# A change to a kernel

A Trainium2 kernel in Tile. Each change is traced through the code before it is run; then its result is given, and at the end why.

## The inputs

From the reference program:

~~~python
kernel_name = 'mk_perceiver_d1_seqx_r4_b5f8c8'
~~~

The reference program's inputs, by name, type and shape:

~~~text
x: float32 [64, 32, 256]
ctx_768: float32 [64, 257, 192]
L0_xattn_Wq: float32 [256, 256]
L0_xattn_bq: float32 [256]
L0_xattn_Wk: float32 [192, 256]
L0_xattn_bk: float32 [256]
L0_xattn_Wv: float32 [192, 256]
L0_xattn_bv: float32 [256]
L0_xattn_Wo: float32 [256, 256]
L0_xattn_bo: float32 [256]
L0_attn_W: float32 [256, 256]
L0_attn_proj: float32 [256]
L0_attn_concat_w: float32 [256, 512]
L0_attn_concat_b: float32 [256]
L0_ffn_Wg: float32 [8, 256]
L0_ffn_W1: float32 [8, 1024, 256]
L0_ffn_b1: float32 [8, 1024]
L0_ffn_Wo: float32 [256, 512]
L0_ffn_bo: float32 [256]
~~~

## The kernel

This version passes the check below. Parts that the changes do not touch are left out, as marked.

~~~python
from contextlib import ExitStack
import concourse.bass as bass
import concourse.tile as tile
from concourse.bass import ds
from concourse import mybir
from concourse.masks import make_identity
from concourse._compat import with_exitstack
F32 = mybir.dt.float32
F32R = mybir.dt.float32r
I32 = mybir.dt.int32
AF = mybir.ActivationFunctionType
ALU = mybir.AluOpType
AX = mybir.AxisListType
PSUM = bass.MemoryType.PSUM
DRAM = bass.MemoryType.DRAM
NK = 257
MS = {mybir.EngineType.PE, mybir.EngineType.Pool}
ORDER = [(w[0], int(w[1:-1]), int(w[-1])) for w in
         "L00 N00 T-10 L01 K20 F00 L02 K21 F01 O-10 T-11 L03 V10 O-11 V11".split()]
KP = 258
FT, FW = 3, 4
PREP = 12
W1AT = {b: [i for i in range(32) if 6 + i * 7 // 4 == b] for b in range(64)}
GRP = [(0, 1), (1, 3), (4, 4), (8, 4), (12, 4)]
CLAMP = 10000.0
EPS = 1e-5
def f32(ap):
    return ap.bitcast(F32)
def stage1(tc, C, x, ctxT, ctl, wq, wk, wv, wvt, wo, bq, bk, bv, bo, w1t, x1d, NB, prep):
    nc = tc.nc
    V, S, G, T = nc.vector, nc.scalar, nc.gpsimd, nc.tensor
    ident, mask4 = C["ident"], C["mask4"]
    NT = NB // 4
    with ExitStack() as ctx:
        wp = ctx.enter_context(tc.tile_pool(name="s1w", bufs=1))
        cx = ctx.enter_context(tc.tile_pool(name="s1c", bufs=2))
        p2 = ctx.enter_context(tc.tile_pool(name="s1b", bufs=2))
        p3 = ctx.enter_context(tc.tile_pool(name="s1d", bufs=3))
        qp = ctx.enter_context(tc.tile_pool(name="s1q", bufs=2))
        dp = ctx.enter_context(tc.tile_pool(name="s1dr", bufs=1, space=DRAM))
        psL = ctx.enter_context(tc.tile_pool(name="psL", bufs=3, space=PSUM))
        psK = ctx.enter_context(tc.tile_pool(name="psK", bufs=2, space=PSUM))
        psP = ctx.enter_context(tc.tile_pool(name="psP", bufs=2, space=PSUM))
        psO = ctx.enter_context(tc.tile_pool(name="psO", bufs=1, space=PSUM))
        W = {}
        def raw512():
            return wp.tile([128, 512], F32, name="w1r", bufs=3)
        def load_w(nm, src):
            r = raw512().rearrange("p (c n) -> p c n", c=2)
            nc.sync.dma_start(r, src.rearrange("(c p) n -> p c n", p=128))
            h = wp.tile([128, 2, 256], F32R, name=nm + "h")
            l = wp.tile([128, 2, 256], F32R, name=nm + "l")
            def split():
                V.tensor_copy(h, r)
                V.tensor_tensor(l, r, f32(h), ALU.subtract)
            W[nm] = h, l
            return r, split
        ct = wp.tile([128, 2, NB], F32, name="ct")
        ktail = wp.tile([128, NB, 2, 2, 2], F32R, name="ktail")
        LO, HI = slice(0, 64), slice(64, 128)
        bqs = wp.tile([128, 2], F32, name="bqs")
        bks = wp.tile([128, 2], F32, name="bks")
        def last_keys(w):
            ps = psK.tile([128, 512], F32, name="kv")
            for c in range(2):
                cs, d = slice(c * 128, c * 128 + 128), slice(c * NB, c * NB + NB)
                T.matmul(ps[:, d], w[:, 0, cs], ct[:, 0], start=True, stop=False)
                T.matmul(ps[:, d], w[0:64, 1, cs], ct[0:64, 1], start=False, stop=True)
            for c in range(2):
                for o, (r, n) in enumerate(((LO, HI), (HI, LO))):
                    src = ps[:, c * NB:c * NB + NB].unsqueeze(2)
                    S.activation(ktail[r, :, c, o], src[r].broadcast_to([64, NB, 2]), AF.Identity, bias=bks[r, c:c + 1])
                    V.scalar_tensor_tensor(ktail[n, :, c, o], src[r].broadcast_to([64, NB, 2]), bks[r, c:c + 1],
                                           f32(ktail[r, :, c, o]), ALU.add, ALU.subtract)
        def load_o():
            Wo = W["o"] = [wp.tile([128, 4, 256], F32R, name="wo" + k) for k in "hl"]
            for i in range(2):
                r = raw512().rearrange("p (c n) -> p c n", c=2)
                d = slice(2 * i, 2 * i + 2)
                nc.sync.dma_start(r, wo[:, d])
                V.tensor_copy(Wo[0][:, d], r)
                V.tensor_tensor(Wo[1][:, d], r, f32(Wo[0][:, d]), ALU.subtract)
            bvc = wp.tile([128, 4], F32R, name="bvc")
            bvf = wp.tile([128, 4], F32, name="bvf")
            nc.scalar.dma_start(bvf, bv)
            V.tensor_copy(bvc, bvf)
            V.tensor_tensor(bvc[64:128], bvf[64:128], f32(bvc[64:128]), ALU.subtract)
            bob = C["bob"]
            nc.scalar.dma_start(bob, bo.rearrange("(o n) -> o n", o=1).broadcast_to([128, 256]))
            bb = psK.tile([128, 512], F32, name="kv")
# ... lines 91 to 97 left out
            vps = psK.tile([128, 512], F32, name="kv")
# ... lines 99 to 103 left out
        vtd = dp.tile([4, NB, 64], F32, name="vtd")
        vtl = {}
        def load_tail(i):
            t = wp.tile([128, 8, 4, 16], F32, name="vtail", bufs=2)
            for h in range(4):
                nc.scalar.dma_start(t[32 * h:32 * h + 32],
                                    vtd[h:h + 1, 8 * i:8 * i + 8].rearrange("o b (g d) -> o b g d", g=4)
                                    .broadcast_to([32, 8, 4, 16]))
            vtl[i] = t
        nm = wp.tile([128, NB, 4], F32, name="nm")
        sums = wp.tile([128, NB, 4], F32, name="sums")
        vts_ = [wp.tile([128, 2, 4, 65], F32, name=f"vsb{i}") for i in range(3)]
        for t in vts_:
            G.memset(t[:, :, :, 64:65], 1.0)
        mh = wp.tile([128, 1], F32, name="mh")
        G.memset(mh, -0.5)
        xt, qd, qq, ln = {}, {}, {}, {}
        def load_x(gi):
            t0, nt = GRP[gi]
            xx = cx.tile([128, 4, 256], F32, name="xx", bufs=3)
            nc.sync.dma_start(xx[:, 0:nt], x[t0 * 128:(t0 + nt) * 128].rearrange("(t p) c -> p t c", p=128))
            for t in range(nt):
                xt[t0 + t] = xx[:, t]
        def lnq(gi, step):
            t0, nt = GRP[gi]
            n = nt * 128
            if step == 0:
                mv = p2.tile([128, 4, 2], F32, name="mv")
                for t in range(nt):
                    st = p2.tile([128, 6], F32, name="st")
                    V.bn_stats(st, xt[t0 + t])
                    V.bn_aggr(mv[:, t, :], st)
                rs, tmp, ve = (p2.tile([128, 4], F32, name=k)[:, 0:nt] for k in ("rs", "tmp", "ve"))
# ... lines 137 to 143 left out
                for t in range(nt):
                    xn = p2.tile([128, 256], F32, name="xn", bufs=4)
                    V.tensor_scalar(xn, xt[t0 + t], mv[:, t, 0:1], rs[:, t:t + 1], ALU.subtract, ALU.mult)
                    ln["xn"].append(xn)
            elif step in (1, 2):
                c = step - 1
                pss = psK.tile([128, 512], F32, name="kv")
                for t in range(nt):
                    T.transpose(pss[:, t * 128:(t + 1) * 128], ln["xn"][t][:, c * 128:(c + 1) * 128], ident)
                h, l = (p2.tile([128, 512], F32R, name=f"xnT{c}{k}", bufs=1)[:, 0:n] for k in range(2))
# ... lines 154 to 156 left out
            else:
                m = step - 3
                pq = psK.tile([128, 512], F32, name="kv")
# ... lines 160 to 164 left out
                qf = p2.tile([128, 512], F32, name="qf")
                S.activation(qf[:, 0:n], pq[:, 0:n], AF.Identity, bias=bqs[:, m:m + 1], scale=0.25)
                ql = qp.tile([128, 512], F32, name=f"ql{m}")
                qe = [qp.tile([128, 512], F32R, name=f"qe{m}{o}") for o in range(2)]
# ... lines 169 to 173 left out
        def qblock(b):
            gi = max(g for g, (t0, nt) in enumerate(GRP) if 4 * t0 <= b)
            o = (b - 4 * GRP[gi][0]) * 32
            dst = [[qp.tile([128, 2, 4, 32], F32R, name=f"qd{c}{k}") for c in range(2)] for k in range(3)]
            for m in range(2):
                for k in range(3):
                    q = qq[gi, m][k][:, o:o + 64].rearrange("p (b o q) -> p b o q", b=2, o=1)
                    G.tensor_tensor(dst[k][m], q.broadcast_to([128, 2, 4, 32]),
                                    mask4.rearrange("p (o h u) -> p o h u", o=1, u=1).broadcast_to([128, 2, 4, 32]), ALU.mult)
            for i in range(2):
                qd[b + i] = [[dst[k][c][:, i].rearrange("p h q -> p (h q)") for c in range(2)] for k in range(3)]
        raw, ch = {}, {}
        def load(b2):
            r = cx.tile([128, 2, 2, KP], F32, name="r", bufs=3)
            nc.sync.dma_start(r, ctxT[:, 2 * b2:2 * b2 + 2].rearrange("(c p) b k -> p c b k", p=128))
            raw[b2] = r
        def ctxsplit(b2):
            r = raw.pop(b2)
            t1 = cx.tile([128, 2, KP], F32R, name="t1")
            t2 = cx.tile([128, 2, KP], F32R, name="t2")
            t3 = cx.tile([128, 2, KP], F32R, name="t3")
            V.tensor_copy(t1, r[:, 0])
            S.copy(t3, r[:, 1])
            G.tensor_tensor(t2, r[:, 0], f32(t1), ALU.subtract)
            G.tensor_tensor(t3[64:128], r[64:128, 1], f32(t3[64:128]), ALU.subtract)
            ch[b2] = (t1, t2, t3)
        kk, kps = {}, {}
        def kproj(b, c):
            t1, t2, t3 = (t[:, b % 2, :] for t in ch[b // 2])
            if c == 0:
                kk[b] = p2.tile([128, 2, 2, KP], F32R, name="ks", bufs=KS_BUFS)
                kps[b] = psK.tile([128, 512], F32, name="kv")
            w1, w2 = ([p[:, c2] for p in W["wk"]] for c2 in range(2))
            cs = slice(c * 128, c * 128 + 128)
            pc = kps[b][:, c * 256:c * 256 + 256]
            for i, (w, t) in enumerate(((w1[0], t1), (w1[1], t1), (w1[0], t2), (w2[0], t3), (w2[1], t3))):
                T.matmul(pc, w[:, cs], t[:, 0:256], start=i == 0, stop=i == 4)
            if c == 1:
                kevac(b)
        def kevac(b):
            ks = kk[b]
            if b > 0:
                ktcopy(b)
            kf = p2.tile([128, 2, 256], F32, name="kf")
            for c in range(2):
                S.activation(kf[:, c], kps[b][:, c * 256:c * 256 + 256], AF.Identity, bias=bks[:, c:c + 1])
            for o, (r, n) in enumerate(((LO, HI), (HI, LO))):
                V.tensor_copy(ks[r, :, o, 0:256], kf[r])
                KL[o].tensor_tensor(ks[n, :, o, 0:256], kf[r], f32(ks[r, :, o, 0:256]), ALU.subtract)
        def ktcopy(b):
            G.tensor_copy(kk[b][:, :, :, 256:258], f32(ktail[:, b]))
        vv, vps = {}, {}
        def vproj(b, kt):
            t1, t2, t3 = (t[:, b % 2, :] for t in ch[b // 2])
            w1, w2 = ([p[:, c2] for p in W["wv"]] for c2 in range(2))
            if kt == 0:
                vps[b] = psK.tile([128, 512], F32, name="kv")
# ... lines 231 to 239 left out
        def logits(b, g):
            if g == 0:
                pp[b] = p2.tile([128, 4, NK], F32, name="P")
            ks, qd_ = kk[b], qd[b]
            c, o = g // 2, g % 2
            r = slice(o * 64, o * 64 + 64)
            L = psL.tile([128, 512], F32, name="L")
            T.matmul(L[:, 0:KP], qd_[o][c], ks[:, c, o], start=True, stop=False)
            T.matmul(L[:, 0:KP], qd_[2][c][r], ks[r, c, o], start=False, stop=True)
            V.tensor_reduce(nm[:, b, g:g + 1], L[:, 0:NK], AX.X, ALU.max, negate=True)
            last["exp"] = S.activation(pp[b][:, g], L[:, 0:NK], AF.Exp, bias=nm[:, b, g:g + 1])
        oq, pts = {}, {}
        def pvT(b, g2):
            pt = psP.tile([128, 4, 128], F32, name="PT")
            for j in range(4):
                T.transpose(pt[:, j], pp[b][:, 2 * g2 + j // 2, (j % 2) * 128:(j % 2) * 128 + 128], ident)
            ps = p3.tile([128, 4, 128], F32, name="PTs")
            EV[g2](ps, pt)
            pts[b, g2] = ps
        def pvO(b, g2):
            v = vv[b]
            i4 = b % 4
            if g2 == 0:
                if i4 == 0:
                    oq["O", b // 4] = p2.tile([128, 4, 4, 16], F32, name="Ob")
                    oq["t", b // 4] = p2.tile([128, 4, 4], F32, name="tb")
                oq["po"] = psO.tile([128, 4, 65], F32, name="O")
            po = oq["po"]
            ps = pts.pop((b, g2))
            for j in range(4):
                g = 2 * g2 + j // 2
                T.matmul(po[:, g], ps[:, j], v[:, j % 2, g], start=j % 2 == 0, stop=j % 2 == 1)
            if g2 == 1:
                G.tensor_copy(oq["t", b // 4][:, i4], pp[b][:, :, 256])
                V.tensor_copy(sums[:, b], po[:, :, 64])
                for h in range(4):
                    r = slice(32 * h, 32 * h + 32)
                    S.copy(oq["O", b // 4][r, i4], po[r, :, 16 * h:16 * h + 16])
        fin = {}
        def finish(t4):
            O, s, t = oq["O", t4], sums[:, 4 * t4:4 * t4 + 4], oq["t", t4]
            if t4 % 2 == 0 and t4 // 2 + 1 < NB // 8:
                load_tail(t4 // 2 + 1)
            xx = xt.pop(t4)
            G.tensor_tensor(xx, xx, C["bob"], ALU.add)
            rec = p2.tile([128, 4, 4], F32, name="rec")
            G.tensor_tensor(s, s, t, ALU.add)
            V.reciprocal(rec, s)
            tv = p2.tile([128, 4, 4, 16], F32, name="tv")
            G.tensor_tensor(tv, vtl[t4 // 2][:, 4 * (t4 % 2):4 * (t4 % 2) + 4], t.unsqueeze(3).broadcast_to([128, 4, 4, 16]), ALU.mult)
            G.tensor_tensor(O, O, tv, ALU.add)
            On = p2.tile([128, 4, 2, 64], F32, name="On")
# ... lines 292 to 295 left out
        def finishT(t4):
            On, xx = fin[t4]
            pt = psP.tile([128, 4, 128], F32, name="PT")
            for i in range(4):
                T.transpose(pt[:, i], On[:, i].rearrange("p a b -> p (a b)"), ident)
            ot = p2.tile([128, 4, 4, 32], F32R, name="ot")
            pv_ = pt.rearrange("p b (h q) -> p h b q", h=4)
            S.copy(ot, pv_)
            V.tensor_tensor(ot[64:128], pv_[64:128], f32(ot[64:128]), ALU.subtract)
            fin[t4] = (ot, xx)
        def finishW(t4):
            ot, xx = fin.pop(t4)
            done.add(t4)
            pxv = psK.tile([128, 512], F32, name="kv")[:, 0:256]
            for h in range(4):
                lt = ot[:, h].rearrange("p b q -> p (b q)")
                T.matmul(pxv, lt, W["o"][0][:, h], start=h == 0, stop=False)
                T.matmul(pxv, lt, W["o"][1][:, h], start=False, stop=h == 3)
            xo = p2.tile([128, 256], F32, name="xo")
            V.tensor_tensor(xo, pxv, xx, ALU.add)
            nc.sync.dma_start(x1d[t4 * 128:(t4 + 1) * 128], xo)
        def plain():
            fl = p2.tile([128, 2], F32, name="fl")
            V.tensor_reduce(fl[:, 0:1], sums, AX.XY, ALU.add)
            V.tensor_reduce(fl[:, 1:2], nm, AX.XY, ALU.max, apply_absolute_value=True)
            ok = p2.tile([128, 2], F32, name="ok")
            V.tensor_tensor(ok[:, 0:1], fl[:, 0:1], fl[:, 0:1], ALU.is_equal)
            V.tensor_scalar(ok[:, 1:2], fl[:, 1:2], 0.9 * CLAMP, None, ALU.is_lt)
            pf = psK.tile([128, 512], F32, name="kv")
            T.matmul(pf[0:1, 0:2], C["one"], ok, start=True, stop=True)
            V.tensor_reduce(C["nok"], pf[0:1, 0:2], AX.X, ALU.add)
            V.tensor_copy(C["noki"], C["nok"])
        EV = (V.tensor_copy, S.copy)
        KL = (V, V)
        KS_BUFS = 3
        NB2 = NB // 2
        fill = fill_rows(tc, wp, C)
        w1 = split_w1(tc, C, wp, w1t)
        load_x(0)
        load(0)
        rk, split_k = load_w("wk", wk)
        nc.scalar.dma_start(bks, bk)
# ... lines 338 to 352 left out
        rv, split_v = load_w("wv", wv)
        load(1)
        lnq(0, 3)
        lnq(0, 4)
# ... lines 357 to 363 left out
        kproj(1, 1)
        load(2)
        lnq(1, 1)
        lnq(1, 2)
# ... lines 368 to 372 left out
        for b in range(NB + 1):
            if b % 2 == 0 and b // 2 + 3 < NB2:
                load(b // 2 + 3)
            if 4 <= b < NB:
                fill(b - 4, last["exp"])
                if b + 5 > NB:
                    fill(b - 4 + NB - 4, last["exp"])
                if b + 1 == NB:
                    fill(NB, last["exp"])
            for i in W1AT.get(b, ()):
                w1(i)
# ... lines 384 to 397 left out
            for op, d, i in ORDER:
# ... lines 399 to 404 left out
                elif op == "F":
                    f = (fT, fW)[i]
                    if f is not None:
                        (finishT, finishW)[i](f)
                elif 0 <= n < NB and not (n == 0 and op in "KV"):
                    {"L": logits, "K": kproj, "V": vproj, "T": pvT, "O": pvO}[op](n, i)
            if b >= 1 and b % 4 == 0:
                if b == NB:
                    plain()
                finish(b // 4 - 1)
                if b == NB:
                    for f in range(NB // 4 - 2, NB // 4):
                        if f not in done:
                            finishT(f)
                            finishW(f)
        ms.close()
def general(tc, C, x, ctxT, wq, wk, wv, wvt, wo, bq, bk, x1d):
    nc = tc.nc
    V, S, G, T = nc.vector, nc.scalar, nc.gpsimd, nc.tensor
    n = nc.values_load(C["noki"][0:1, 0:1], min_val=0, max_val=256)
    with tc.If(n < 256):
        with ExitStack() as ctx:
            p = ctx.enter_context(tc.tile_pool(name="ge", bufs=1))
            ps = ctx.enter_context(tc.tile_pool(name="gep", bufs=1, space=PSUM))
            w = {}
            for nm, src, k in (("q", wq, 128), ("k", wk, 64), ("v", wv, 64)):
                w[nm] = p.tile([128, 2, 256], F32, name="w" + nm)
                nc.sync.dma_start(w[nm][:, 0], src[0:128])
                nc.sync.dma_start(w[nm][0:k, 1], src[128:128 + k])
            wos = p.tile([64, 4, 256], F32, name="wos")
            nc.sync.dma_start(wos, wo[0:64])
            bqt = p.tile([16, 2, 8], F32, name="bqt")
            nc.sync.dma_start(bqt, bq.rearrange("(e d) c -> d c e", d=16))
            V.tensor_scalar(bqt, bqt, 0.25, None, ALU.mult)
            bkt = p.tile([16, 2, 8], F32, name="bkt")
            nc.sync.dma_start(bkt, bk.rearrange("(e d) c -> d c e", d=16))
            mh = p.tile([32, 1], F32, name="mh")
            G.memset(mh, -0.5)
            ok = p.tile([128, 1], F32, name="ok")
            G.memset(ok, 1.0)
            with tc.For_i(0, 64) as b:
                xx = p.tile([32, 256], F32, name="xx")
                nc.sync.dma_start(xx, x.rearrange("(b q) c -> b q c", q=32)[ds(b, 1)].rearrange("o q c -> (o q) c"))
                ct = p.tile([128, 2, KP], F32, name="ct")
                nc.sync.dma_start(ct[:, 0], ctxT[0:128, ds(b, 1)].rearrange("p o k -> p (o k)"))
                nc.sync.dma_start(ct[0:64, 1], ctxT[128:192, ds(b, 1)].rearrange("p o k -> p (o k)"))
                st = p.tile([32, 6], F32, name="st")
                V.bn_stats(st, xx)
                mv = p.tile([32, 2], F32, name="mv")
                V.bn_aggr(mv, st)
                rs = p.tile([32, 1], F32, name="rs")
                rstd(nc, p, rs, mv[:, 1:2], mh, "g")
                xn = p.tile([32, 256], F32, name="xn")
                V.tensor_scalar(xn, xx, mv[:, 0:1], rs, ALU.subtract, ALU.mult)
                pt = ps.tile([128, 3, 128], F32, name="pt")
                for c in range(2):
                    T.transpose(pt[:, c, 0:32], xn[:, c * 128:c * 128 + 128], C["ident"][0:32, 0:32])
                xnT = p.tile([128, 2, 32], F32, name="xnT")
                V.tensor_copy(xnT, pt[:, 0:2, 0:32])
                v = p.tile([128, 3, 256], F32, name="v")
                for kt, k in enumerate((128, 128, 1)):
                    pv = ps.tile([128, 256], F32, name="pv")
# ... lines 467 to 470 left out
                O = p.tile([128, 4, 16], F32, name="O")
                for g in range(4):
                    L = ps.tile([128, 512], F32, name="L")
                    for h in range(4):
                        hs = slice((4 * g + h) * 16, (4 * g + h) * 16 + 16)
                        hc = slice(4 * g + h, 4 * g + h + 1)
                        pq = ps.tile([16, 512], F32, name="pq")
                        T.matmul(pq[:, 0:32], w["q"][:, 0, hs], xnT[:, 0], start=True, stop=False)
                        T.matmul(pq[:, 0:32], w["q"][:, 1, hs], xnT[:, 1], start=False, stop=True)
                        q = p.tile([16, 32], F32, name="q")
                        S.activation(q, pq[:, 0:32], AF.Identity, bias=bqt.rearrange("d c e -> d (c e)")[:, hc], scale=0.25)
                        pk = ps.tile([16, 512], F32, name="pk")
                        T.matmul(pk[:, 0:NK], w["k"][:, 0, hs], ct[:, 0, 0:NK], start=True, stop=False)
                        T.matmul(pk[:, 0:NK], w["k"][0:64, 1, hs], ct[0:64, 1, 0:NK], start=False, stop=True)
                        k = p.tile([16, KP], F32, name="k")
                        S.activation(k[:, 0:NK], pk[:, 0:NK], AF.Identity, bias=bkt.rearrange("d c e -> d (c e)")[:, hc])
                        T.matmul(L[32 * h:32 * h + 32, 0:NK], q, k[:, 0:NK], start=True, stop=True)
                    Ls = p.tile([128, NK], F32, name="Ls")
                    V.tensor_copy(Ls, L[:, 0:NK])
                    eq = p.tile([128, NK], F32, name="eq")
                    V.tensor_tensor(eq, Ls, Ls, ALU.is_equal)
                    e1 = p.tile([128, 1], F32, name="e1")
# ... lines 493 to 495 left out
                    m = p.tile([128, 1], F32, name="m")
                    V.tensor_reduce(m, Ls, AX.X, ALU.max, negate=True)
                    P = p.tile([128, NK], F32, name="P")
                    sm = p.tile([128, 1], F32, name="sm")
# ... lines 500 to 503 left out
                    PT = p.tile([128, 3, 128], F32, name="PT")
                    V.tensor_copy(PT[:, 0:2], pt[:, 0:2])
                    V.tensor_copy(PT[0:1, 2], pt[0:1, 2])
                    po = ps.tile([128, 64], F32, name="po")
# ... lines 508 to 513 left out
                OT = p.tile([64, 128], F32, name="OT")
                V.tensor_copy(OT, pt[0:64, 0])
                px = ps.tile([32, 256], F32, name="px")
# ... lines 517 to 521 left out
            pn = ps.tile([1, 1], F32, name="pn")
# ... lines 523 to 525 left out
def uniform(tc, C, x, ctxT, wvt, wo, x1d):
    nc = tc.nc
    V, T = nc.vector, nc.tensor
    n = nc.values_load(C["noki"][0:1, 0:1], min_val=0, max_val=256)
    with tc.If(n < 128):
        with ExitStack() as ctx:
            p = ctx.enter_context(tc.tile_pool(name="un", bufs=1))
            p2 = ctx.enter_context(tc.tile_pool(name="un2", bufs=2))
            ps = ctx.enter_context(tc.tile_pool(name="unp", bufs=1, space=PSUM))
            dr = ctx.enter_context(tc.tile_pool(name="und", bufs=1, space=DRAM))
            mean = p.tile([128, 2, 64], F32, name="mean")
            w = p.tile([128, 2, 256], F32, name="w")
            wos = p.tile([64, 4, 256], F32, name="wos")
            nc.sync.dma_start(wos, wo[0:64])
            pm = ps.tile([64, 256], F32, name="pm")
            for c, k in ((0, 128), (1, 64)):
                nc.sync.dma_start(w[0:k, c], wvt[c * 128:c * 128 + k])
                for i in range(4):
                    t = p2.tile([128, 16, KP], F32, name="t")
# ... lines 545 to 548 left out
            v = p.tile([64, 256], F32, name="v")
            V.tensor_copy(v, pm)
            pt = ps.tile([64, 4, 64], F32, name="pt")
            for h in range(4):
                T.transpose(pt[:, h], v[:, h * 64:h * 64 + 64], C["ident"][0:64, 0:64])
            vt = p.tile([64, 4, 64], F32, name="vt")
            V.tensor_copy(vt, pt)
            po = ps.tile([64, 256], F32, name="po")
            for h in range(4):
                T.matmul(po, vt[:, h], wos[:, h], start=h == 0, stop=h == 3)
            r = p.tile([64, 256], F32, name="r")
            V.tensor_tensor(r, po, C["bob"][0:64], ALU.add)
            rd = dr.tile([64, 256], F32, name="rd")
            nc.sync.dma_start(rd, r)
            for i in range(16):
                xx = p2.tile([128, 256], F32, name="xx")
                rr = p2.tile([128, 256], F32, name="rr")
# ... lines 566 to 570 left out
def consts(tc, pool):
    nc = tc.nc
    ident = pool.tile([128, 128], F32, name="ident")
    make_identity(nc, ident)
    mask4 = pool.tile([128, 4], F32, name="mask4")
    nc.vector.tensor_reduce(mask4, ident.rearrange("p (s h d) -> p h s d", s=2, h=4), AX.XY, ALU.add)
    one = pool.tile([128, 1], F32, name="one")
    nc.gpsimd.memset(one, 1.0)
    bob = pool.tile([128, 256], F32, name="bob")
    nok = pool.tile([1, 1], F32, name="nok")
    noki = pool.tile([1, 1], I32, name="noki")
    return {"ident": ident, "mask4": mask4, "one": one, "bob": bob, "nok": nok, "noki": noki}
BF = mybir.dt.bfloat16
U32 = mybir.dt.uint32
E = 8
NTOK = 2048
NSLOT = 39
NSURE = 36
ROW = 257
NEG = -3.4028234663852886e38
def follow(tc, late, early):
    tc.add_manual_dep(late.ins, early.ins.name,
                      mybir.DependencyInfo(mybir.DependencyClass.Sync, mybir.DependencyReason.SCHED_ONLY),
                      reason="leaves the memory to the loads that are needed first")
def rstd(nc, pool, out, var, half, tag):
    V = nc.vector
    shape = list(var.shape)
    ve = pool.tile(shape, F32, name=tag + "rs_v")
    t = pool.tile(shape, F32, name=tag + "rs_t")
    V.tensor_scalar(ve, var, EPS, None, ALU.add)
    nc.gpsimd.tensor_tensor(out, ve, half.broadcast_to(shape), ALU.pow)
    V.tensor_tensor(t, out, out, ALU.mult)
    V.scalar_tensor_tensor(t, t, -0.5, ve, ALU.mult, ALU.mult)
    V.scalar_tensor_tensor(out, t, 1.5, out, ALU.add, ALU.mult)
def split_w1(tc, C, pool, w1t):
    nc = tc.nc
    n = 512
    def step(b):
        sl = slice(b * n, b * n + n)
        h = pool.tile([128, n], F32R, name="w1h", bufs=2)
        l = pool.tile([128, n], F32R, name="w1l", bufs=2)
        nc.sync.dma_start(f32(l), w1t[:, sl])
        nc.vector.tensor_copy(h, f32(l))
        nc.gpsimd.tensor_tensor(l, f32(l), f32(h), ALU.subtract)
        nc.sync.dma_start(f32(C["w1hd"][:, sl]), f32(h))
        nc.sync.dma_start(f32(C["w1ld"][:, sl]), f32(l))
    return step
def stage23(tc, C, x1d, wot, bo2, out):
    with ExitStack() as ctx:
        big = ctx.enter_context(tc.tile_pool(name="big", bufs=1))
        dp = ctx.enter_context(tc.tile_pool(name="s3dr", bufs=1, space=DRAM))
        xs = C["xs"]
        gb = dp.tile([2 * NTOK + 1 + 128 * NSLOT, 512], F32, name="gb")
        x2d = dp.tile([NTOK, 256], F32, name="x2d")
        cc = big.tile([128, 16, 2], F32, name="cc")
        ei = big.tile([1, 2, NSLOT + 1], I32, name="ei")
        w1p = ctx.enter_context(ExitStack())
        wp = w1p.enter_context(tc.tile_pool(name="s23w", bufs=1))
        W1h = wp.tile([128, 2, 2, E * 512], F32R, name="W1h")
        W1l = wp.tile([128, 2, 2, E * 512], F32R, name="W1l")
        gate(tc, C, x1d, W1h, W1l, cc, ei, xs, x2d)
        x2s = {}
        def keep(after):
            j = 0
            for n, name in ((2, "w2h"), (2, "w2l"), (4, "cwh"), (4, "cwl")):
                t = f32(C["wp2"].tile([128, n, 256], F32R, name=name))
                follow(tc, tc.nc.scalar.dma_start(t, x2d[128 * j:128 * (j + n)].rearrange("(u p) c -> p u c", p=128)), after)
                for u in range(n):
                    x2s[j + u] = t[:, u]
                j += n
        slots(tc, C, W1h, W1l, ei, xs, gb, keep)
        w1p.close()
        combine(tc, C, wot, bo2, gb, cc, x2d, x2s, out)
def prepare2(tc, C, pool, stage, w2, proj, cwt, cb, wgt, b1, after):
    nc = tc.nc
    V, G = nc.vector, nc.gpsimd
    D = {}
    def wsplit(src, n, name, key):
        h = pool.tile([128, n, 256], F32R, name=name + "h")
        l = pool.tile([128, n, 256], F32R, name=name + "l")
        for i in range(0, n, 2):
            raw = stage.tile([128, 512], F32, name="w1r", bufs=3).rearrange("p (c n) -> p c n", c=2)
            follow(tc, nc.sync.dma_start(raw, src[i * 128:(i + 2) * 128].rearrange("(c p) n -> p c n", p=128)), after())
            yield
            V.tensor_copy(h[:, i:i + 2], raw)
            V.tensor_tensor(l[:, i:i + 2], raw, f32(h[:, i:i + 2]), ALU.subtract)
        D[key] = h, l
    yield from wsplit(w2, 2, "w2", "W")
    yield from wsplit(cwt, 4, "cw", "C")
    D["pj"] = pool.tile([128, 2], F32, name="pj")
    follow(tc, nc.sync.dma_start(D["pj"], proj.rearrange("(c p) -> p c", p=128)), after())
    D["wg"] = pool.tile([128, 2, E], F32, name="wg")
    follow(tc, nc.sync.dma_start(D["wg"], wgt.rearrange("(c p) e -> p c e", p=128)), after())
    yield
    cr = stage.tile([128, 512], F32, name="w1r", bufs=3)[:, 0:256]
    G.memset(cr[0:64], 0.0)
    cb2 = pool.tile([64, 256], F32R, name="cb2")
    V.tensor_copy(cb2, cr[0:64])
    ct = stage.tile([128, 512], F32, name="w1r", bufs=3)[:, 0:256]
    follow(tc, nc.sync.dma_start(ct[0:1], cb.rearrange("(o n) -> o n", o=1)), after())
    V.tensor_copy(cb2[0:1], ct[0:1])
    V.tensor_tensor(cb2[32:33], ct[0:1], f32(cb2[0:1]), ALU.subtract)
    co = stage.tile([128, 512], F32, name="w1r", bufs=3)[:, 0:256]
    G.memset(co[0:64, 0:128], 1.0)
    one2 = pool.tile([64, 1], F32R, name="one2")
# ... lines 676 to 678 left out
    br = stage.tile([128, 512], F32, name="b1r", bufs=1)
    G.memset(br[0:64], 0.0)
    b1p = pool.tile([64, 512], F32R, name="b1p")
    V.tensor_copy(b1p, br[0:64])
    bt = stage.tile([128, 512], F32, name="b1r", bufs=1)
    follow(tc, nc.sync.dma_start(bt[0:16], b1), after())
    V.tensor_copy(b1p[0:16], bt[0:16])
    V.tensor_tensor(b1p[32:48], bt[0:16], f32(b1p[0:16]), ALU.subtract)
    yield
    sel = pool.tile([64, 16], F32R, name="sel")
# ... lines 689 to 691 left out
    D["half"] = half = pool.tile([128, 1], F32, name="half")
    G.memset(half, -0.5)
    D["ones"] = ones = pool.tile([128, 1], BF, name="ones")
    G.memset(ones, 1.0)
    D["tri"] = tri = pool.tile([128, 128], BF, name="tri")
# ... lines 697 to 700 left out
    mf = stage.tile([128, 512], F32, name="w1r", bufs=3)[:, 0:64]
    G.memset(mf, 1.0)
    D["late"] = late = pool.tile([128, 1], F32, name="late")
    G.memset(late, 1.0)
    for b in range(2):
        r = slice(64 * b, 64 * b + 64)
        G.affine_select(mf[r], mf[r], pattern=[[-1, 64]], base=-1, channel_multiplier=1,
                        compare_op=ALU.is_ge, fill=0.0)
        G.affine_select(late[r], late[r], pattern=[[0, 1]], base=-2, channel_multiplier=1,
                        compare_op=ALU.is_ge, fill=0.0)
    D["caus"] = caus = pool.tile([128, 64], I32, name="caus")
    V.tensor_copy(caus, mf)
    yield
    D["eid"] = eid = pool.tile([128, 2, 2, E], F32, name="eid")
    G.iota(eid, pattern=[[0, 4], [1, E]], base=0, channel_multiplier=0, allow_small_or_imprecise_dtypes=True)
    D["ebase"] = ebase = pool.tile([128, E], F32, name="ebase")
    G.iota(ebase, pattern=[[NTOK, E]], base=0, channel_multiplier=0, allow_small_or_imprecise_dtypes=True)
    D["tokid"] = tokid = pool.tile([128, 16, 2], F32, name="tokid")
    G.iota(tokid, pattern=[[128, 16], [NTOK, 2]], base=0, channel_multiplier=1, allow_small_or_imprecise_dtypes=True)
    yield
    D["Lb"] = [pool.tile([128, 2, 64], F32, name=f"Lb{i}") for i in range(2)]
    D["BD"] = [pool.tile([128, 2, 2, 64], F32, name=f"BD{i}") for i in range(2)]
# ... lines 723 to 726 left out
    D["macc"] = macc = pool.tile([128, 17, E], BF, name="macc")
    G.memset(macc[:, 0], 0.0)
    D["le"] = le = pool.tile([1, E, E], F32, name="le")
# ... lines 730 to 732 left out
    D["si"] = si = pool.tile([1, NSLOT], F32, name="si")
    G.iota(si, pattern=[[1, NSLOT]], base=0, channel_multiplier=0, allow_small_or_imprecise_dtypes=True)
    C["D"] = D
def gate(tc, C, x1d, W1h, W1l, cc, ei, xs, x2d):
    nc = tc.nc
    V, S, G, T = nc.vector, nc.scalar, nc.gpsimd, nc.tensor
    ident = C["ident"]
    D = C["D"]
# ... lines 741 to 745 left out
    with ExitStack() as ctx:
        p1 = ctx.enter_context(tc.tile_pool(name="s2a", bufs=1))
        p2 = ctx.enter_context(tc.tile_pool(name="s2b", bufs=2))
        p3 = ctx.enter_context(tc.tile_pool(name="s2c", bufs=3))
        ps = ctx.enter_context(tc.tile_pool(name="ps2", bufs=1, space=PSUM))
        x1v = x1d.rearrange("(t q) c -> t q c", q=32)
        sc_insts = []
        X = {}
        def norm(xx, xn, tag):
            mv = p2.tile([128, 2, 2], F32, name=tag + "mv")
            for u in range(2):
                st = p2.tile([128, 6], F32, name=f"{tag}st{u}")
                V.bn_stats(st, xx[:, u])
                V.bn_aggr(mv[:, u], st)
            rs = p2.tile([128, 2], F32, name=tag + "rs")
            rstd(nc, p2, rs, mv[:, :, 1], half, tag)
            for u in range(2):
                V.tensor_scalar(xn[u], xx[:, u], mv[:, u, 0:1], rs[:, u:u + 1], ALU.subtract, ALU.mult)
        dp = ctx.enter_context(tc.tile_pool(name="s2dr", bufs=1, space=DRAM))
        ed = dp.tile([2, 32, 256], F32, name="ed")
        def first_steps():
            e2 = p1.tile([128, 512], F32, name="hp")
            e1, early = e2[0:64, 0:256], e2[0:64, 256:512]
            nc.scalar.dma_start(e1, x1d[0:64])
            st = p1.tile([64, 6], F32, name="est")
            mv = p1.tile([64, 2], F32, name="emv")
            rs = p1.tile([64, 1], F32, name="ers")
# ... lines 773 to 778 left out
        def s_load(g):
            x1 = p3.tile([128, 2, 256], F32, name="x1", bufs=5)
            for b in range(2):
                q0 = 4 * g + b
                nc.sync.dma_start(x1[64 * b:64 * b + 64], x1v[:, q0:q0 + 3:2, :])
            X[g] = {"x1": x1}
        def s_norm(g):
            d = X[g]
            xn = p3.tile([128, 2, 256], F32, name="xn")
# ... lines 788 to 791 left out
            pt = ps.tile([128, 2, 2, 128], F32, name="psN")
# ... lines 793 to 795 left out
            xh = p3.tile([128, 2, 2, 128], F32R, name="xh")
            xl = p3.tile([128, 2, 2, 128], F32R, name="xl")
# ... lines 798 to 800 left out
        def s_score(g):
            d = X[g]
            ph = ps.tile([128, 2, 256], F32, name="psA")
# ... lines 804 to 810 left out
            hp = p1.tile([128, 512], F32, name="hp").rearrange("p (m t) -> p m t", m=2)
            S.activation(hp, ph, AF.Tanh)
            sc = ps.tile([128, 2, 2, 64], F32, name="psB")
# ... lines 814 to 816 left out
            L, A = Lb[g % 2], BD[g % 2]
# ... lines 818 to 820 left out
            mx = p2.tile([128, 2], F32, name="mx")
            V.tensor_reduce(mx, L, AX.X, ALU.max, negate=True)
            ex = p2.tile([128, 2, 64], F32, name="ex")
            sm = p2.tile([128, 2], F32, name="sm")
# ... lines 825 to 830 left out
        def s_context(g):
            d, A = X[g], BD[g % 2]
            pa = ps.tile([128, 2, 128], F32, name="psB")
            for u in range(2):
                T.transpose(pa[:, u], A[:, u].rearrange("p b s -> p (b s)"), ident)
            at = p1.tile([128, 2, 128], F32, name="at")
            S.copy(at, pa)
            pc = ps.tile([128, 2, 2, 128], F32, name="psX")
# ... lines 839 to 841 left out
            chh = p2.tile([128, 2, 2, 128], F32R, name="chh")
            cl = p2.tile([128, 2, 2, 128], F32R, name="cl")
# ... lines 844 to 846 left out
        def s_concat(g):
            d = X[g]
            po = ps.tile([128, 2, 256], F32, name="psO")
# ... lines 850 to 857 left out
            th = p1.tile([128, 2, 256], F32, name="th")
# ... lines 859 to 861 left out
        def s_gate(g):
            d = X[g]
            rows = [[p3.tile([128, ROW], F32, name=f"row{u}")] for u in range(2)]
# ... lines 865 to 867 left out
            pt = ps.tile([128, 2, 2, 128], F32, name="psT")
# ... lines 869 to 871 left out
            xg = p1.tile([128, 2, 2, 128], F32, name="xg")
            S.copy(xg, pt)
            pg = ps.tile([128, 2, E], F32, name="psG")
# ... lines 875 to 878 left out
        def s_route(g):
            d = X.pop(g)
            rows, pg, j = d["rows"], d["pg"], 2 * g
            for u in range(2):
                rows[u].append(p2.tile([128, ROW], F32, name=f"rowb{u}"))
# ... lines 884 to 886 left out
            top = p2.tile(b8, F32, name="top")
            ti = p2.tile(b8, U32, name="ti")
# ... lines 889 to 891 left out
            oh = p2.tile([128, 2, 2, E], F32, name="oh")
            V.tensor_tensor(oh, ti[:, :, 0:2].unsqueeze(3).broadcast_to([128, 2, 2, E]), eid, ALU.is_equal)
            M = p2.tile(b8, BF, name="M")
            V.tensor_tensor(M, oh[:, :, 0], oh[:, :, 1], ALU.add)
            V.tensor_tensor(macc[:, j + 1], macc[:, j], M[:, 0], ALU.add)
            pr = ps.tile(b8, F32, name="psR")
# ... lines 898 to 901 left out
            es = p2.tile(b8, F32, name="es")
            V.tensor_tensor(es, top, top[:, :, 0:1].broadcast_to(b8), ALU.subtract)
            S.activation(es, es, AF.Exp)
            sk = p2.tile([128, 2, 2], F32, name="sk")
            V.tensor_reduce(sk[:, :, 0], es, AX.X, ALU.add)
            V.tensor_reduce(sk[:, :, 1], es[:, :, 0:2], AX.X, ALU.add)
            rk = p2.tile([128, 2], F32, name="rk")
# ... lines 909 to 911 left out
            R = p2.tile(b8, F32, name="R")
            V.tensor_tensor(R, pr, ebase.unsqueeze(1).broadcast_to(b8), ALU.add)
            V.tensor_tensor(oh, oh, R.unsqueeze(2).broadcast_to([128, 2, 2, E]), ALU.mult)
            iu = p2.tile([128, 2, 2], U32, name="iu")
# ... lines 916 to 927 left out
        NG = 8
# ... lines 929 to 944 left out
        pr = ps.tile([128, 2, E], F32, name="psG")
        T.matmul(pr[:, 0], ones.broadcast_to([128, 128]), macc[:, 16], start=True, stop=True)
        n = p1.tile([1, E], F32, name="n")
        V.tensor_scalar(n, pr[0:1, 0], 127.0, None, ALU.add)
        ni = p1.tile([1, E], I32, name="ni")
# ... lines 950 to 953 left out
        cum = p1.tile([1, E], F32, name="cum")
        V.tensor_reduce(cum, le, AX.X, ALU.add)
        ge = p1.tile([1, NSLOT, E], F32, name="ge")
        V.tensor_tensor(ge, si.unsqueeze(2).broadcast_to([1, NSLOT, E]), cum.unsqueeze(1).broadcast_to([1, NSLOT, E]),
                        ALU.is_ge)
        ef = p1.tile([1, NSLOT], F32, name="ef")
        V.tensor_reduce(ef, ge, AX.X, ALU.add)
        V.tensor_tensor(ge, ge, n.unsqueeze(1).broadcast_to([1, NSLOT, E]), ALU.mult)
        of = p1.tile([1, NSLOT], F32, name="of")
# ... lines 963 to 970 left out
def slots(tc, C, W1h, W1l, ei, xs, gb, keep):
    nc = tc.nc
    V, S, G, T = nc.vector, nc.scalar, nc.gpsimd, nc.tensor
    ident = C["ident"]
    with ExitStack() as ctx:
        wp = ctx.enter_context(tc.tile_pool(name="s3w", bufs=1))
        p2 = ctx.enter_context(tc.tile_pool(name="s3b", bufs=2))
        p3 = ctx.enter_context(tc.tile_pool(name="s3c", bufs=3))
        psT = ctx.enter_context(tc.tile_pool(name="psT3", bufs=2, space=PSUM))
        psH = ctx.enter_context(tc.tile_pool(name="psH3", bufs=6, space=PSUM))
        dummy = wp.tile([128, NSLOT], F32, name="dummy")
        G.iota(dummy, pattern=[[128, NSLOT]], base=2 * NTOK + 1, channel_multiplier=1, allow_small_or_imprecise_dtypes=True)
        b1s = wp.tile([128, 2, E * 512], F32, name="b1s")
        b1p, sel = C["D"]["b1p"], C["D"]["sel"]
        for i in range(16):
            ph = psH.tile([128, 512], F32, name="H")
# ... lines 987 to 994 left out
        def fetch(s):
            r0 = nc.sync.value_load(ei[0:1, 1, s:s + 1], min_val=0, max_val=E * NTOK)
            xr = p3.tile([128, ROW], F32, name="xr", bufs=4)
            nc.sync.dma_start(xr, xs[ds(r0, 128), :])
            pend[s] = xr
        xt = {}
        def prep(s):
            xr = pend.pop(s)
            pt = psT.tile([128, 2, 128], F32, name="T")
            for c in range(2):
                T.transpose(pt[:, c], xr[:, c * 128:(c + 1) * 128], ident)
            xh = p2.tile([128, 2, 128], F32R, name="xh")
            xl = p2.tile([128, 2, 128], F32R, name="xl")
            S.copy(xh, pt)
            V.tensor_tensor(xl, pt, f32(xh), ALU.subtract)
            di = p3.tile([128, 1], F32, name="di")
            V.scalar_tensor_tensor(di, xr[:, 256:257], 0.0, dummy[:, s:s + 1], ALU.is_lt, ALU.mult)
            V.tensor_tensor(di, di, xr[:, 256:257], ALU.add)
            du = p3.tile([128, 1], U32, name="du")
            V.tensor_copy(du, di)
            xt[s] = (xh, xl, du)
        def run(first, z):
# ... lines 1017 to 1019 left out
            for s in range(first, z):
# ... lines 1021 to 1028 left out
                for h in (1, 0):
                    ph = psH.tile([128, 512], F32, name="H")
# ... lines 1031 to 1035 left out
                    hs = p2.tile([128, 512], F32, name=f"hs{h}")
# ... lines 1037 to 1039 left out
                g = p3.tile([128, 512], F32, name="g")
# ... lines 1041 to 1052 left out
def combine(tc, C, wot, bo2, gb, cc, x2d, x2s, out):
    nc = tc.nc
    V, S, G, T = nc.vector, nc.scalar, nc.gpsimd, nc.tensor
    ident = C["ident"]
    with ExitStack() as ctx:
        wp = ctx.enter_context(tc.tile_pool(name="s4w", bufs=1))
        p2 = ctx.enter_context(tc.tile_pool(name="s4b", bufs=2))
        p3 = ctx.enter_context(tc.tile_pool(name="s4c", bufs=3))
        psT = ctx.enter_context(tc.tile_pool(name="psT4", bufs=3, space=PSUM))
        psO = ctx.enter_context(tc.tile_pool(name="psO4", bufs=3, space=PSUM))
        raw = wp.tile([128, 4, 256], F32, name="wor")
        nc.scalar.dma_start(raw, wot.rearrange("(c p) n -> p c n", p=128))
        Oh = wp.tile([128, 4, 256], F32R, name="Oh")
        Ol = wp.tile([128, 4, 256], F32R, name="Ol")
        V.tensor_copy(Oh, raw)
        V.tensor_tensor(Ol, raw, f32(Oh), ALU.subtract)
        bob = wp.tile([128, 256], F32, name="bob2")
        nc.scalar.dma_start(bob, bo2.rearrange("(o n) -> o n", o=1).broadcast_to([128, 256]))
        cs = wp.tile([128, 16], F32, name="cs")
# ... lines 1072 to 1074 left out
        def prep(j):
            g1 = p3.tile([128, 512], F32, name="g1", bufs=4)
            g2 = p3.tile([128, 512], F32, name="g2", bufs=4)
            r = slice(128 * j, 128 * j + 128)
            nc.sync.dma_start(g1, gb[r])
            nc.sync.dma_start(g2, gb[NTOK + 128 * j:NTOK + 128 * j + 128])
            t = p2.tile([128, 512], F32, name="t")
            S.activation(t, g1, AF.Copy, scale=cc[:, j, 0:1])
            gs = p2.tile([128, 512], F32, name="gs")
            V.scalar_tensor_tensor(gs, g2, cc[:, j, 1:2], t, ALU.mult, ALU.add)
            pt = psT.tile([128, 4, 128], F32, name="T")
            for c in range(4):
                T.transpose(pt[:, c], gs[:, c * 128:(c + 1) * 128], ident)
            gh = p2.tile([128, 4, 128], F32R, name="gh", bufs=3)
            gl = p2.tile([128, 4, 128], F32R, name="gl", bufs=3)
            S.copy(gh, pt)
            V.tensor_tensor(gl, pt, f32(gh), ALU.subtract)
            st[j] = (gh, gl)
        prep(0)
        for j in range(16):
# ... lines 1095 to 1097 left out
            if x2 is None:
                x2 = p3.tile([128, 256], F32, name="x2")
                nc.sync.dma_start(x2, x2d[128 * j:128 * j + 128])
            bo = p2.tile([128, 256], F32, name="bo")
# ... lines 1102 to 1104 left out
            po = psO.tile([128, 256], F32, name="O")
# ... lines 1106 to 1110 left out
            o = p3.tile([128, 256], F32, name="o")
# ... lines 1112 to 1114 left out
def fill_rows(tc, pool, C):
    nc = tc.nc
    xs = C["xs"]
    z = pool.tile([128, 2, ROW], F32, name="zrows")
    nc.vector.memset(z, 0.0)
    nc.vector.memset(z[:, :, 256:257], -1.0)
    n = E * NTOK // 256
    def step(i, after):
        if i < n:
            d = nc.sync.dma_start(xs[256 * i:256 * i + 256].rearrange("(p a) c -> p (a c)", p=128),
                                  z.rearrange("p a c -> p (a c)"))
        elif i == n:
            d = nc.sync.dma_start(xs[E * NTOK:], z[:, 0])
        else:
            return
        follow(tc, d, after)
    return step
@with_exitstack
def kernel_body(ctx: ExitStack, tc: tile.TileContext, x, ctxT, ctl, wq, wk, wv, wvt, wo, bq, bk, bv, bo,
                          w2, proj, cwt, cb, wgt, w1t, b1, wot, bo2, out):
    cp = ctx.enter_context(tc.tile_pool(name="const", bufs=1))
    dp = ctx.enter_context(tc.tile_pool(name="cdr", bufs=1, space=DRAM))
    C = consts(tc, cp)
    C["xs"] = dp.tile([E * NTOK + 128, ROW], F32, name="xs")
    for n in ("w1hd", "w1ld"):
        C[n] = dp.tile([128, 4 * E * 512], F32R, name=n)
    x1d = dp.tile([NTOK, 256], F32, name="x1d")
    wp2 = ctx.enter_context(tc.tile_pool(name="s2w", bufs=1))
    C["wp2"] = wp2
    def prep(stage, after):
        return prepare2(tc, C, wp2, stage, w2, proj, cwt, cb, wgt, b1, after)
    stage1(tc, C, x, ctxT, ctl, wq, wk, wv, wvt, wo, bq, bk, bv, bo, w1t, x1d, 64, prep)
    general(tc, C, x, ctxT, wq, wk, wv, wvt, wo, bq, bk, x1d)
    stage23(tc, C, x1d, wot, bo2, out)
_INS = ["x", "ctxT", "ctl", "wq", "wk", "wv", "wvt", "wo", "bq", "bk", "bv", "bo",
        "w2", "proj", "cwt", "cb", "wgt", "w1t", "b1", "wot", "bo2"]
def _layout(i):
# ... lines 1152 to 1154 left out
    def twice(a):
        return np.concatenate([a, a[128:192]], 0)
    wv = i["L0_xattn_Wv"]
    wo = i["L0_xattn_Wo"].reshape(4, 4, 16, 256).transpose(0, 2, 1, 3).reshape(64, 4, 256)
    return {
# ... lines 1160 to 1169 left out
        "bv": np.tile(i["L0_xattn_bv"].reshape(4, 4, 16).transpose(0, 2, 1).reshape(64, 4), (2, 1)),
# ... lines 1171 to 1181 left out
def kernel(**inputs):
# ... lines 1183 to 1188 left out
    for name in _INS:
        a = np.ascontiguousarray(laid[name])
        arrays[f"in_{name}_dram"] = a
        args.append(nc.dram_tensor(f"in_{name}_dram", a.shape, mybir.dt.from_np(a.dtype), kind="ExternalInput").ap())
    args.append(nc.dram_tensor("out_0_dram", (NTOK, 256), F32, kind="ExternalOutput").ap())
# ... lines 1194 to 1198 left out
~~~

## The check

Each version is built for the chip and then run in the instruction-level simulator with its race detector on. The run must end, and the outputs must be finite and agree with the reference within bounds. A version can fail by a data race, a semaphore race, a deadlock, NaN or inf, wrong values, a read of memory that it has not written, or a refusal by the build. The simulator fills memory that was never written with NaN and refuses most reads of bytes that still belong to an earlier tile. Tile gives a tile its slot at its first write; tiles of one tag take their slots in the order in which the code first writes them, while other ready work may be reordered; a deadlock over slots is found when the kernel is built.

## Change 1, to the kernel above

~~~diff
--- before.py
+++ after.py
@@ -20,7 +20,7 @@
 KP = 258
 FT, FW = 3, 4
 PREP = 12
-W1AT = {b: [i for i in range(32) if 6 + i * 7 // 4 == b] for b in range(64)}
+W1L, W1S, W1B = 0, 2, 3
 GRP = [(0, 1), (1, 3), (4, 4), (8, 4), (12, 4)]
 CLAMP = 10000.0
 EPS = 1e-5
@@ -330,7 +330,7 @@
         KS_BUFS = 3
         NB2 = NB // 2
         fill = fill_rows(tc, wp, C)
-        w1 = split_w1(tc, C, wp, w1t)
+        w1l, w1s = split_w1(tc, C, wp, w1t)
         load_x(0)
         load(0)
         rk, split_k = load_w("wk", wk)
@@ -370,7 +370,7 @@
         done = set()
         ms = ctx.enter_context(ExitStack())
         ms.enter_context(tc.manual_schedule(engines=MS))
-        for b in range(NB + 1):
+        for b in range(NB + 2):
             if b % 2 == 0 and b // 2 + 3 < NB2:
                 load(b // 2 + 3)
             if 4 <= b < NB:
@@ -379,8 +379,10 @@
                     fill(b - 4 + NB - 4, last["exp"])
                 if b + 1 == NB:
                     fill(NB, last["exp"])
-            for i in W1AT.get(b, ()):
-                w1(i)
+            if b - W1L in range(NB):
+                w1l(b - W1L)
+            if b - W1S in range(NB):
+                w1s(b - W1S)
             if b == PREP:
                 steps = prep(wp, lambda: last["exp"])
             if b >= PREP and b % 2 == 0:
@@ -604,17 +606,21 @@
     V.scalar_tensor_tensor(out, t, 1.5, out, ALU.add, ALU.mult)
 def split_w1(tc, C, pool, w1t):
     nc = tc.nc
-    n = 512
-    def step(b):
-        sl = slice(b * n, b * n + n)
-        h = pool.tile([128, n], F32R, name="w1h", bufs=2)
-        l = pool.tile([128, n], F32R, name="w1l", bufs=2)
-        nc.sync.dma_start(f32(l), w1t[:, sl])
-        nc.vector.tensor_copy(h, f32(l))
-        nc.gpsimd.tensor_tensor(l, f32(l), f32(h), ALU.subtract)
+    n = 256
+    raws = {}
+    def load(i):
+        raws[i] = raw = pool.tile([128, n], F32, name="w1x", bufs=W1B)
+        nc.sync.dma_start(raw, w1t[:, i * n:i * n + n])
+    def step(i):
+        sl = slice(i * n, i * n + n)
+        raw = raws.pop(i)
+        h = pool.tile([128, n], F32R, name="w1h", bufs=3)
+        l = pool.tile([128, n], F32R, name="w1l", bufs=3)
+        nc.vector.tensor_copy(h, raw)
+        nc.gpsimd.tensor_tensor(l, raw, f32(h), ALU.subtract)
         nc.sync.dma_start(f32(C["w1hd"][:, sl]), f32(h))
         nc.sync.dma_start(f32(C["w1ld"][:, sl]), f32(l))
-    return step
+    return load, step
 def stage23(tc, C, x1d, wot, bo2, out):
     with ExitStack() as ctx:
         big = ctx.enter_context(tc.tile_pool(name="big", bufs=1))
@@ -676,11 +682,11 @@
     V.tensor_copy(one2, co[0:64, 0:1])
     D["cb2"], D["one2"] = cb2, one2
     yield
-    br = stage.tile([128, 512], F32, name="b1r", bufs=1)
+    br = stage.tile([128, 512], F32, name="w1r", bufs=3)
     G.memset(br[0:64], 0.0)
     b1p = pool.tile([64, 512], F32R, name="b1p")
     V.tensor_copy(b1p, br[0:64])
-    bt = stage.tile([128, 512], F32, name="b1r", bufs=1)
+    bt = stage.tile([128, 512], F32, name="w1r", bufs=3)
     follow(tc, nc.sync.dma_start(bt[0:16], b1), after())
     V.tensor_copy(b1p[0:16], bt[0:16])
     V.tensor_tensor(b1p[32:48], bt[0:16], f32(b1p[0:16]), ALU.subtract)
~~~

### Trace

1. Hunks in order.
 - `W1AT` is replaced by `W1L, W1S, W1B = 0, 2, 3`.
 - `split_w1` now returns a pair, bound as `w1l, w1s`.
 - The main loop runs over `range(NB + 2)`, so b goes 0..65 instead of 0..64.
 - The `w1(i)` calls become `w1l(b - W1L)` and `w1s(b - W1S)`, each guarded by `in range(NB)`.
 - `split_w1` uses n = 256, a new tag `w1x` (3 slots, F32), and tags `w1h` and `w1l` with 3 slots of [128, 256]. The DRAM tiles `w1hd` and `w1ld` are written in 256-column pieces.
 - In `prepare2`, `br` and `bt` leave tag `b1r` (1 slot) for tag `w1r` (3 slots).
 No PSUM bank and no explicit semaphore is touched.

2. Coverage of the weight. `C[n] = dp.tile([128, 4 * E * 512], ...)` with E = 8 has 16384 columns. The old code took chunks 0..31 of 512, which is 16384. The new chunks i = 0..63 of 256 give 64 × 256 = 16384. Loads run at b = 0..63. Steps run at b − 2 in 0..63, so at b = 2..65, and b = 65 exists because of the longer loop. The last step, i = 63, writes columns 16128..16383. No column is left for the gate phase to find unwritten, and none is past the end. Loading and storing use the same `i * n`, so the layout of the DRAM copies is unchanged.

3. Is `raws[i]` always present when popped? At b = 0 `load(0)`, at b = 1 `load(1)`. At b = 2 `load(2)` then `step(0)`, which pops key 0. At b = 33 come `load(33)` and `step(31)`. At b = 64 only `step(62)` runs, and at b = 65 only `step(63)`. Each key is set two trips before its pop. The inner `load` is local to `split_w1` and does not replace stage1's `load(b2)`.

4. Slots of `w1x`. First writes are the DMAs, in order 0, 1, 2, 3. Chunks 0, 1 and 2 take slots 0, 1 and 2, all before `step(0)`. Chunk 3 at b = 3 needs chunk 0's slot, whose readers `tensor_copy(h, raw)` and `tensor_tensor(l, raw, f32(h), ...)` were written at b = 2. With a distance of 2 and 3 slots, at most three tiles are live. No first write waits for a reader that comes later in the code, so no cycle arises here.

5. Slots of `w1h` and `w1l`. Chunk 3's `h` takes chunk 0's slot after its readers: the Pool subtract and `dma_start(f32(C["w1hd"][:, sl]), f32(h))`. Chunk 3's `l` waits for the store of chunk 0's `l`. Both stores are written in `step(0)`, before `step(3)`. Pool is under `manual_schedule(engines=MS)`, so its subtract may hold up later Pool work. What it waits for is a load issued two trips back, a Vector copy in the same step and a store three trips back. None of those depends on a later Pool instruction of the printed code. The subtract at b = 65 follows `finish(15)`'s Pool work, which also does not wait on it.

6. Ordering of the memory accesses. DMA completion is not FIFO per issuing engine, as the Trainium skill's DMA page says, so program order on sync would not protect a reused slot. The protection must be semaphore waits, which the tile's release gives: it depends on every accessor, both stores included. Stores to `w1hd` for different i touch disjoint columns. The consumers read the `w1hd` and `w1ld` tiles in `gate`, in left-out lines. As these are tracked DRAM tiles, the later reads depend on the writes of the columns they read.

7. Operand legality. `raw` is F32 [128, 256] in SBUF and `w1t[:, i*n:i*n+n]` is F32 of the same shape, so the load neither casts nor reshapes. `tensor_copy(h, raw)` writes F32R from F32, as the old `f32(l)` source did. The Pool subtract reads SBUF only, so the PSUM ban on GpSimd is not met. Vector starts at partition 0 throughout. The old in-place subtract (`l` from `f32(l)`) becomes out of place, and every byte of `l` that the store reads is written by that subtract.

8. Space in pool `s1w`, per partition. Old: `w1h` 2 × 2048, `w1l` 2 × 2048, `b1r` 2048, together 10240 bytes. New: `w1x` 3 × 1024, `w1h` 3 × 1024, `w1l` 3 × 1024, together 9216. Tag `w1r` stays at 3 × 2048, since its tiles are already [128, 512] F32. The total shrinks by 1024 bytes, which rules out a space refusal from this change.

9. `w1r` in `prepare2`. From `cr`, the printed sequence is `cr`, `ct`, `co`, `br`, `bt`, `mf`. `br`'s memset waits for `V.tensor_copy(cb2, cr[0:64])`, written earlier. `bt`'s DMA waits for the readers of `ct` or of `co`, whichever slot it takes; `ct`'s are the copy and subtract into `cb2`, also earlier. `co`'s printed reader is `tensor_copy(one2, ...)`, earlier too, and `mf` comes after them all. Could a late reader of an old tile block one of these? The printed ones all precede. Lines 676 to 678, 689 to 691 and 697 to 700 are partly or wholly unseen; no claim is made for them.

10. Does `br` or `bt` expose stale data in shared slots? `G.memset(br[0:64], 0.0)` covers all 512 columns of partitions 0..63, and `tensor_copy(b1p, br[0:64])` reads exactly those. `bt[0:16]` is written by the DMA, and both readers take `bt[0:16]`. The `b1p[32:48]` subtract reads `bt[0:16]` and `b1p[0:16]`, two inputs starting in the same quadrant. The earlier tile's contents in partitions 64..127 are never read.

11. What else runs at b = 65? `load` needs even b; `fill` needs b < NB; prep's advance needs even b; the `finish`/`plain` block needs b % 4 == 0, and 65 % 4 is 1. In ORDER, T and O have d = −1, so if n = b + d it is 64, which fails `0 <= n < NB`; L gives 65 and K or V give more. The `F` entries depend on `fT` and `fW`, and `N` on its own branch, in left-out lines 384 to 397 and 399 to 404. Finish work for a group comes at b = 4f + 4, and offsets 3 and 4 from that give residues 3 and 0, not 1; the exact formula is unseen. The final `finishT`/`finishW` loop stays under `b == NB`.

12. Names. `W1B` is a module global read inside `split_w1`. The printed users of `w1` in `kproj` and `vproj` assign it locally, so dropping the outer `w1` leaves no printed dangling use.

13. Weighing. No printed line gives a fault. The riskiest new access is the `w1x` load of chunk i + 3 into chunk i's slot; it is closed by `step(i)` being written at b = i + 2, one trip before that load, with `bufs=W1B` equal to 3. The residual doubt is the extra trip b = 65 through left-out lines. The forecast is a pass.

Verdict before the run: it passes the check (chance of passing: 87 in 100).

### Result

The version passed the check.

## Why change 1 passed

A near version was refused by the build:

~~~text
ValueError: Not enough space for pool "s1q" with 36 kb per partition, max_allocated=0 in MemoryType.SB. There was 35.5625 kb per partition left
  Pool allocated at kernel.py:39
  line 1201, in kernel: kernel_body(tc, *args)
~~~

From that version to this one:

~~~diff
--- before.py
+++ after.py
@@ -683,9 +683,9 @@
     D["cb2"], D["one2"] = cb2, one2
     yield
-    br = stage.tile([128, 512], F32, name="b1r", bufs=1)
+    br = stage.tile([128, 512], F32, name="w1r", bufs=3)
     G.memset(br[0:64], 0.0)
     b1p = pool.tile([64, 512], F32R, name="b1p")
     V.tensor_copy(b1p, br[0:64])
-    bt = stage.tile([128, 512], F32, name="b1r", bufs=1)
+    bt = stage.tile([128, 512], F32, name="w1r", bufs=3)
     follow(tc, nc.sync.dma_start(bt[0:16], b1), after())
     V.tensor_copy(b1p[0:16], bt[0:16])
~~~

The tight place is SBUF space, per partition. The change adds `w1x` at 3 × 1024 = 3072 bytes and shrinks `w1h` and `w1l` from 2 × 2048 to 3 × 1024 each, 8192 to 6144 together: a net growth of 1024 bytes. What pays for it is `br` and `bt` taking `name="w1r", bufs=3`, a tag already sized [128, 512] F32, which drops the 2048 bytes of `b1r`. The whole change thus frees 1024 bytes.

The near version kept `name="b1r", bufs=1` and was refused: pool "s1q" needed 36 kb with 35.5625 kb left, 0.4375 kb short. Giving back the 2 kb of `b1r` leaves 37.5625 kb, so "s1q" fits with 1.5625 kb over. The rule, from the message, is that a pool must fit in what earlier pools leave. The page's rule that tiles of one tag share `bufs` slots of the largest size explains why the move costs nothing.

Sharing is safe on the printed lines: `cr`'s reader `V.tensor_copy(cb2, cr[0:64])`, `ct`'s two printed readers and `co`'s `tensor_copy(one2, ...)` are all written before `br` and `bt`. The `w1x` ring holds because `step(i)` is written one trip before `load(i + 3)`. A chip run was not run.

The trace in hindsight. The forecast was right. Step 8 decided it: 10240 bytes became 9216, recounted the same, and the near version's refusal shows that the 2048 bytes of `b1r` were what mattered. Step 4 gave the slot order of `w1x`, and step 9 the order of the `w1r` tiles. Steps 9 and 11 rested partly on left-out lines: unseen `w1r` users, and how `fT` and `fW` are set at b = 65. The result settles for this check that neither deadlocks the build nor spoils the output; it settles nothing about the chip.

To carry over. When a change adds a tag and splits buffers in a nearly full SBUF, add up the bytes of every tag it touches, including a tag that is merged into another: here the merged `b1r` was the difference between fitting and 0.4375 kb too little.
